# A change to a kernel

A Trainium2 kernel in raw Bass. Each change is traced through the code before it is run; then its result is given, and at the end why.

## The inputs

The reference program's inputs, by name, type and shape:

~~~text
x: float32 [8, 100, 2048]
ctx_4096: float32 [8, 722, 2048]
g_xattn: float32 [1]
g_ffn: float32 [1]
L0_ffn_qweight: int32 [2048, 1536]
L0_ffn_weight_scale: float32 [2048, 1]
L0_ffn_weight_zero_point: float32 [2048, 1]
L0_ffn_bias: float32 [2048]
~~~

## The kernel

This version passes the check below. Parts that the changes do not touch are left out, as marked.

~~~python
from contextlib import ExitStack
import concourse.bass as bass
from concourse import mybir
F32 = mybir.dt.float32
F32R = mybir.dt.float32r
F16 = mybir.dt.float16
I32 = mybir.dt.int32
U16 = mybir.dt.uint16
ALU = mybir.AluOpType
ACT = mybir.ActivationFunctionType
AX = mybir.AxisListType
EPS = 1e-5
X_SCALE = 256.0
BIAS16 = 1024 + 32
def flamingo_block(nc, x, ctx_in, g_xattn, g_ffn, qweight, wscale, wzero, wbias, out):
    B, R, D = x.shape
    K = ctx_in.shape[1]
    N, WP = qweight.shape
    P = 128
    CH = D // P
    GW = K // 2
    assert K % 2 == 0 and GW <= 512 and R <= P
    ROWS = [P, P, GW - 2 * P] * 2
    FIRST = [0, P, 2 * P, GW, GW + P, GW + 2 * P]
    NT = len(ROWS)
    NCH = D // 512
    G4 = D // 4
    LAST = B - 1
    RING = 5
    AHEAD = 3
    MW = GW + GW % 2
    NB = N // 512
    MT = -(-B * R // P)
    MROWS = [min(P, B * R - m * P) for m in range(MT)]
    RT = 4
    EARLY = (LAST * R) // P
    TAIL = MROWS[-1]
    STRIPS = P // 32
    assert TAIL <= 32 and CH % STRIPS == 0 and EARLY == MT - 2
    with ExitStack() as stack:
        def sb(name, shape, dt=F32):
            return stack.enter_context(nc.sbuf_tensor(name, shape, dt))
        def psum(name, shape):
            return stack.enter_context(nc.psum_tensor(name, shape, F32))
# ... lines 45 to 55 stand in the diff
        xa = sb("xa", [P, D])
        xres = sb("xres", [P, D])
        rows = sb("rows", [P, D])
        E = sb("E", [P, 2, GW])
        pT = sb("pT", [P, NT, R])
        ident = sb("ident", [P, P])
        ident16 = sb("ident16", [P, P], F16)
        fold = sb("fold", [P, 32])
        stats = sb("stats", [P, 2, NCH, 6])
        mr = sb("mr", [P, 2, 2])
        ln = sb("ln", [P, 2, 4])
        half = sb("half", [P, 1])
        soft = sb("soft", [P, 2, 4])
        cent = sb("cent", [P, 2])
        rsum = sb("rsum", [P, 2])
        rs_all = sb("rs_all", [P, MT])
        gates = sb("gates", [P, 2])
        tg = sb("tg", [P, 3])
        def region(par, t, n=1):
            return raw[:, par, t:t + n, :].rearrange("p t d -> p (t d)")
        wraw = [region(0, k)[:, 0:WP].bitcast(I32) for k in range(2)]
        unp = [region(0, 2)[:, k * 1024:(k + 1) * 1024].bitcast(U16).rearrange("p (j g) -> p j g", j=4) for k in range(2)]
        WT = [region(0, 3, 2).bitcast(F16).rearrange("p (c n) -> p c n", c=CH),
# ... lines 79 to 87 stand in the diff
        pv = [psum(f"pv{n}", [P, 512]) for n in range(NCH)]
        T = [psum(f"T{k}", [P, 512]) for k in range(2)] + pv[0:2]
        ACC = [S[:, 0, :], S[:, 1, :]] + [b[:, :] for b in pv]
        NA = len(ACC)
        s_raw = [[sem(f"s_raw{p}{t}") for t in range(NT)] for p in range(2)]
        s_xa0 = sem("s_xa0")
        s_xa = sem("s_xa")
        s_xres = sem("s_xres")
        s_gate = sem("s_gate")
        s_x1out = sem("s_x1out")
# ... lines 98 to 103 stand in the diff
        s_id0 = sem("s_id0")
        s_id = sem("s_id")
        s_half = sem("s_half")
        s_tanh = sem("s_tanh")
        s_turned = [sem(f"s_turned{k}") for k in range(4)]
        s_free = [sem(f"s_free{k}") for k in range(4)]
# ... lines 110 to 117 left out
        s_pvt = sem("s_pvt")
        s_pv = sem("s_pv")
# ... lines 120 to 126 left out
        s_q = sem("s_q")
        s_mid = sem("s_mid")
        s_rows = sem("s_rows")
        s_rs = sem("s_rs")
        s_hi = sem("s_hi")
        s_u1 = sem("s_u1")
        s_u = sem("s_u")
        s_tg = sem("s_tg")
        s_k = sem("s_k")
        s_consts = sem("s_consts")
# ... lines 137 to 139 left out
        s_wn = sem("s_wn")
        s_wt = [sem(f"s_wt{k}") for k in range(RT)]
        s_y = sem("s_y")
        s_acc = sem("s_acc")
        s_e1 = sem("s_e1")
        s_e2 = sem("s_e2")
        s_mul = sem("s_mul")
# ... lines 147 to 154 stand in the diff
        fill("q", 0, 4)
        fill("S", 0, 2 * CH)
        fill("q", 1, 4)
# ... lines 158 to 181 stand in the diff
            def load_ctx(b, t):
                sp.dma_start(raw[0:ROWS[t], b % 2, t, :], ctx_in[b, FIRST[t]:FIRST[t] + ROWS[t], :]).then_inc(s_raw[b % 2][t], 16)
            sp.dma_start(xa[0:R, :], x[0]).then_inc(s_xa0, 16)
            for t in range(NT):
                load_ctx(0, t)
            for k, g in enumerate((g_xattn, g_ffn)):
                sp.dma_start(gates[:, k:k + 1], g.partition_broadcast(P)).then_inc(s_gate, 16)
            for t in range(NT):
                load_ctx(1, t)
            for b in range(2, B):
                for t in range(NT):
                    if t < NT - 1:
                        sp.wait_ge(s_pvt, (b - 2) * (NT - 1) + t + 1)
# ... lines 195 to 217 stand in the diff
                if nb == 0 and m == EARLY:
                    sp.wait_ge(s_x1out, 16 * B)
# ... lines 220 to 248 stand in the diff
        @block.gpsimd
        def _(pool):
            pool.memset(ident[:, :], 0.0).then_inc(s_id0, 1)
            pool.memset(ident16[:, :], 0.0).then_inc(s_id0, 1)
            pool.memset(half[:, :], -0.5).then_inc(s_half, 1)
            pool.wait_ge(s_id0, 2)
            for m in (ident, ident16):
                pool.affine_select(out=m[:, :], in_=m[:, :], compare_op=ALU.not_equal, fill=1.0,
                                   base=0, pattern=[[-1, P]], channel_multiplier=1).then_inc(s_id, 1)
            pool.memset(fold[:, :], 0.0).then_inc(s_fold, 1)
            for k in range(STRIPS):
                pool.wait_ge(s_fold, k + 1)
                pool.affine_select(out=fold[:, :], in_=fold[:, :], compare_op=ALU.not_equal, fill=1.0,
# ... lines 262 to 264 left out
            def rstd(k, b):
# ... lines 266 to 270 left out
                pool.tensor_scalar(vt, mr[0:R, k, 1:2], EPS, None, ALU.add).then_inc(s_var, 1)
                pool.wait_ge(s_var, q + 1)
                pool.tensor_tensor(y0, vt, half[0:R, :], ALU.pow).then_inc(s_pow, 1)
                pool.wait_ge(s_pow, q + 1)
                pool.tensor_tensor(a, y0, y0, ALU.mult).then_inc(s_nt, 1)
                pool.wait_ge(s_nt, q * 3 + 1)
                pool.tensor_tensor(a, a, vt, ALU.mult).then_inc(s_nt, 1)
                pool.wait_ge(s_nt, q * 3 + 2)
                pool.tensor_scalar(c, a, -0.5 * to, 1.5 * to, ALU.mult, ALU.add).then_inc(s_nt, 1)
                pool.wait_ge(s_nt, q * 3 + 3)
                pool.tensor_tensor(mr[0:R, k, 1:2], y0, c, ALU.mult).then_inc(s_rstd[k], 1)
            def next_x(b):
                f = bank("q", b - 1, 3)
                pool.wait_ge(s_turned[f[0]], f[1] + 1)
                pool.dma_start(xa[0:R, :], x[b]).then_inc(s_xa, 16)
            def x1_out(i):
                pool.wait_ge(s_x1, i * NCH + NCH)
# ... lines 288 to 294 stand in the diff
                pool.dma_start(xres[0:R, :], x[i]).then_inc(s_xres, 16)
            rstd(0, 0)
            pool.dma_start(xres[0:R, :], x[0]).then_inc(s_xres, 16)
            next_x(1)
            rstd(0, 1)
            for i in range(B):
                if i + 2 < B:
                    next_x(i + 2)
                if i >= 1:
                    x1_out(i - 1)
                    rstd(1, i - 1)
# ... lines 306 to 315 stand in the diff
            def copied(kind, i, f, dst, src, **how):
                k, u = bank(kind, i, f)
                act.wait_ge(s_turned[k], u + 1)
                act.activation(dst, src(T[k]), ACT.Copy, **how).then_inc(s_free[k], 1)
            def queries(b):
                for f in range(4):
                    k, u = bank("q", b, f)
                    act.wait_ge(s_turned[k], u + 1)
                    act.activation(qT[:, 0, 4 * f:4 * f + 4, :], T[k][:, 0:4 * R].rearrange("p (c r) -> p c r", r=R),
                                   ACT.Copy).then_inc(s_qhi, 1)
            def context(b):
                for f in range(2 * CH):
                    k, u = bank("S", b, f)
                    act.wait_ge(s_turned[k], u + 1)
                    act.activation(khi[:, (b * 2 * CH + f) % RING, 0:GW], T[k][:, 0:GW], ACT.Copy).then_inc(s_khi, 1)
            def exps(b):
                if b >= 1:
                    k, u = bank("P", b - 1, 1)
                    act.wait_ge(s_turned[k], u + 1)
                act.wait_ge(s_nmax, b + 1)
                act.activation(E[0:R, :, :], S[0:R, :, 0:GW], ACT.Exp, bias=soft[0:R, b % 2, 0:1],
                               accum_out=soft[0:R, b % 2, 1:2]).then_inc(s_exp, 1)
            def probs(b):
                for f in range(2):
                    k, u = bank("P", b, f)
# ... lines 341 to 352 stand in the diff
                    copied("W", n, f, WT[nb % 2][:, 8 * f:8 * f + 8, rt * P:(rt + 1) * P],
# ... lines 354 to 369 stand in the diff
                    act.wait_ge(s_y, nb * MT)
                act.wait_ge(s_strips, nb + 1)
                act.activation(parts, ACC[(nb * MT + MT - 1) % NA][:, :], ACT.Copy).then_inc(s_parts, 1)
            queries(0)
            context(0)
            act.wait_ge(s_gate, 32)
            act.activation(tg[:, 0:2], gates[:, :], ACT.Tanh).then_inc(s_tanh, 1)
            exps(0)
            queries(1)
# ... lines 379 to 403 stand in the diff
                        weights_dma(n)
        @block.vector
        def _(dve):
            def row_stats(k, b, src):
                for c in range(NCH):
                    dve.bn_stats(stats[0:R, k, c, :], src[0:R, c * 512:(c + 1) * 512]).then_inc(s_stat[k], 1)
                dve.wait_ge(s_stat[k], b * NCH + NCH)
                dve.bn_aggr(mr[0:R, k, :], stats[0:R, k, :, :].rearrange("p a b -> p (a b)")).then_inc(s_aggr[k], 1)
            def ln1_stats(b):
# ... lines 413 to 416 left out
                row_stats(0, b, xa)
            def ln1_norm(b):
                dve.wait_ge(s_rstd[0], b + 1)
                dve.tensor_scalar(xa[0:R, :], xa[0:R, :], mr[0:R, 0, 0:1], mr[0:R, 0, 1:2], ALU.subtract,
                                  ALU.mult).then_inc(s_q, 1)
# ... lines 422 to 424 left out
            def coef(b):
# ... lines 426 to 430 left out
                dve.tensor_scalar(soft[0:R, b % 2, 3:4], soft[0:R, b % 2, 2:3], tg[0:R, 0:1], None, ALU.mult).then_inc(s_coef, 1)
            def residual(i):
                dve.wait_ge(s_xres, 16 * i + 16)
                dve.wait_ge(s_coef, i + 1)
                for n in range(NCH):
                    dve.wait_ge(s_pv, i * NCH + n + 1)
                    piece = xres[0:R, n * 512:(n + 1) * 512]
                    dve.scalar_tensor_tensor(out=piece, in0=pv[n][0:R, :], scalar=soft[0:R, i % 2, 3:4], in1=piece,
                                             op0=ALU.mult, op1=ALU.add).then_inc(s_x1, 1)
            def ln2_stats(i):
                dve.wait_ge(s_x1, i * NCH + NCH)
# ... lines 442 to 449 stand in the diff
            def ln2_scale(i):
                dve.wait_ge(s_mid, i + 1)
                dve.wait_ge(s_rstd[1], i + 1)
# ... lines 453 to 474 stand in the diff
                for j, w in ((0, 0), (2, 1), (3, 2)):
# ... lines 476 to 490 stand in the diff
                if j == 0:
                    dve.wait_ge(s_consts, 2)
                    dve.wait_ge(s_rsin[0], 16)
                if nb == 0 and m == EARLY:
                    dve.wait_ge(s_rsin[1], 16 * (MT - EARLY))
                dve.wait_ge(s_x1t[j % 4], 16 * (j // 4) + 16)
                dve.scalar_tensor_tensor(out=t[0:r, :], in0=cB[0:r, cols], scalar=rs_all[0:r, m:m + 1], in1=t[0:r, :],
                                         op0=ALU.mult, op1=ALU.add).then_inc(s_e1, 1)
                dve.wait_ge(s_e1, j + 1)
                dve.tensor_tensor(t[0:r, :], t[0:r, :], bB[0:r, cols], ALU.add).then_inc(s_e2, 1)
            def after(j):
                nb, m = divmod(j, MT)
                r, cols, o = MROWS[m], slice(nb * 512, (nb + 1) * 512), ot[j % 4]
                if j >= 4:
                    dve.wait_ge(s_out[j % 4], 16 * (j // 4))
                dve.wait_ge(s_y, j + 1)
                dve.tensor_tensor(o[0:r, :], ACC[j % NA][0:r, :], scB[0:r, cols], ALU.mult).then_inc(s_mul, 1)
                dve.wait_ge(s_mul, j + 1)
                dve.wait_ge(s_e2, j + 1)
                dve.tensor_tensor(o[0:r, :], o[0:r, :], x1t[j % 4][0:r, :], ALU.add).then_inc(s_o, 1)
            def queries_lo(b):
                for f in range(4):
                    k, u = bank("q", b, f)
                    dve.wait_ge(s_qhi, 4 * b + f + 1)
                    dve.tensor_tensor(qT[:, 1, 4 * f:4 * f + 4, :], T[k][:, 0:4 * R].rearrange("p (c r) -> p c r", r=R),
                                      qT[:, 0, 4 * f:4 * f + 4, :].bitcast(F32), ALU.subtract).then_inc(s_free[k], 1)
            def context_lo(b, between):
                for f in range(2 * CH):
                    if f in between:
                        between[f]()
                    k, u = bank("S", b, f)
                    slot = (b * 2 * CH + f) % RING
                    dve.wait_ge(s_khi, b * 2 * CH + f + 1)
                    dve.tensor_tensor(klo[:, slot, 0:GW], T[k][:, 0:GW], khi[:, slot, 0:GW].bitcast(F32),
                                      ALU.subtract).then_inc(s_free[k], 1)
# ... lines 526 to 529 left out
            queries_lo(0)
# ... lines 531 to 533 left out
            dve.tensor_scalar(tg[:, 2:3], tg[:, 1:2], 1.0 / X_SCALE, None, ALU.mult).then_inc(s_tg, 1)
            dve.wait_ge(s_tg, 1)
            queries_lo(1)
            for i in range(B):
                if i >= 1:
                    residual(i - 1)
                if i < LAST:
                    context_lo(i + 1, {})
                    row_max(i + 1)
                if i >= 1:
                    ln2_stats(i - 1)
                    ln2_center(i - 1)
                if i + 2 < B:
# ... lines 547 to 584 stand in the diff
            def turn(kind, i, f, blocks):
                k, u = bank(kind, i, f)
                if u >= 1:
                    pe.wait_ge(s_free[k], u)
                for dst, src, n in blocks:
                    last = pe.transpose(dst(T[k]), src, ident[0:n, 0:n])
                last.then_inc(s_turned[k], 1)
            def written(kind, i, f):
                k, u = bank(kind, i, f)
# ... lines 594 to 602 stand in the diff
                    if f < 2 * CH:
                        g, c = divmod(f, CH)
                        if c == 0:
                            for t in range(3):
                                pe.wait_ge(s_raw[b % 2][3 * g + t], 16 * (b // 2) + 16)
                        if b >= 2 and f in (2, 3):
                            pe.wait_ge(s_x1, (b - 2) * NCH + f - 1)
                        turn("S", b, f, [(lambda s, t=t: s[:, t * P:t * P + ROWS[t]],
                                          raw[0:ROWS[t], b % 2, 3 * g + t, c * P:(c + 1) * P], ROWS[t]) for t in range(3)])
                    if f >= AHEAD:
                        e = f - AHEAD
                        g, c = divmod(e, CH)
                        slot = (b * 2 * CH + e) % RING
                        if e == 0:
                            if b >= 1:
                                pe.wait_ge(s_exp, b)
                            for d in range(2, 4):
                                written("q", b, d)
                        pe.wait_ge(s_khi, b * 2 * CH + e + 1)
                        for h in range(2):
                            pe.matmul(S[0:R, g, 0:MW], qT[:, h, c, :], khi[:, slot, :], start=(c == 0 and h == 0), stop=False)
                        written("S", b, e)
                        last = pe.matmul(S[0:R, g, 0:MW], qT[:, 0, c, :], klo[:, slot, :], start=False, stop=(c == CH - 1))
                last.then_inc(s_scores, 1)
            def probs(b):
                pe.wait_ge(s_exp, b + 1)
# ... lines 629 to 639 stand in the diff
                        last = pe.matmul(pv[n][0:R, :], pT[0:ROWS[t], t, :], raw[0:ROWS[t], b % 2, t, n * 512:(n + 1) * 512],
                                         start=(t == 0), stop=(t == NT - 1))
                        if t == NT - 1:
# ... lines 643 to 653 stand in the diff
                    k, u = bank("W", n, f)
                    pe.wait_ge(s_free[k], u)
                    for c in range(8 * f, 8 * f + 8):
                        q, gb = divmod(c, G4 // P)
# ... lines 658 to 677 stand in the diff
                    pe.wait_ge(s_x1, LAST * NCH + j - 1)
# ... lines 679 to 698 stand in the diff
            def add_strips(nb):
                j = nb * MT + MT - 1
                pe.wait_ge(s_parts, nb + 1)
                pe.matmul(ACC[j % NA][0:TAIL, :], fold[:, 0:TAIL], parts, start=True, stop=True).then_inc(s_y, 1)
            pe.wait_ge(s_id, 2)
            pe.wait_ge(s_fold, 1 + STRIPS)
            pe.wait_ge(s_pad, 2)
# ... lines 706 to 729 stand in the diff
                        multiply(nb, m)
                    else:
                        add_strips(nb)
_INS = ["x", "ctx_4096", "g_xattn", "g_ffn", "L0_ffn_qweight", "L0_ffn_weight_scale", "L0_ffn_weight_zero_point", "L0_ffn_bias"]
def kernel(**inputs):
# ... lines 735 to 739 left out
    for name in _INS:
        a = np.ascontiguousarray(inputs[name])
        arrays[f"in_{name}"] = a
        args.append(nc.dram_tensor(f"in_{name}", a.shape, mybir.dt.from_np(a.dtype), kind="ExternalInput").ap())
    shape = np.asarray(inputs["x"]).shape
    args.append(nc.dram_tensor("out_y", shape, F32, kind="ExternalOutput").ap())
# ... lines 746 to 748 left out
~~~

## The check

Each version is built for the chip and then run in the instruction-level simulator with its race detector on. The run must end, and the outputs must be finite and agree with the reference within bounds. A version can fail by a data race, a semaphore race, a deadlock, NaN or inf, wrong values, a read of memory that it has not written, or a refusal by the build. The simulator fills memory that was never written with NaN and refuses most reads of bytes that still belong to an earlier tile.

## Change 1, to the kernel above

~~~diff
--- before.py
+++ after.py
@@ -45,11 +45,13 @@
         def sem(name):
             return stack.enter_context(nc.semaphore(name))
         x1_dram = nc.dram_tensor("x1_scratch", (B, R, D), F32, kind="Internal").ap()
+        rows_dram = nc.dram_tensor("rows_scratch", (B * R, D), F32, kind="Internal").ap()
         rs_dram = nc.dram_tensor("rs_scratch", (B * R, 1), F32, kind="Internal").ap()
         x1_rows = x1_dram.rearrange("b r d -> (b r) d")
         out_rows = out.rearrange("b r n -> (b r) n")
         raw = sb("raw", [P, 2, NT, D])
-        xT = sb("xT", [P, 2, CH, B * R], F16)
+        extra = sb("extra", [P, 6, D])
+        xT_tail = sb("xT_tail", [P, 2, CH, 32], F16)
         qT = sb("qT", [P, 2, CH, R], F32R)
         khi = sb("khi", [P, RING, MW], F32R)
         klo = sb("klo", [P, RING, MW], F32R)
@@ -79,9 +81,10 @@
               region(1, 2, 2).bitcast(F16).rearrange("p (c n) -> p c n", c=CH)]
         wn = [xa[:, k * 1024:(k + 1) * 1024].bitcast(F16) for k in range(2)]
         parts = E[:, :, :].rearrange("p g k -> p (g k)")[:, 0:512]
-        scB = region(0, 5)
-        bB = region(1, 0)
-        cB = region(1, 1)
+        scB, bB, cB = (extra[:, 2 + k, :] for k in range(3))
+        xrow = [xa, extra[:, 5, :]]
+        xT = [b.bitcast(F16).rearrange("p (h c r) -> p h c r", h=2, c=CH)
+              for b in (extra[:, 0, :], extra[:, 1, :], region(0, 5), region(1, 0), region(1, 1), xres[:, :])] + [xT_tail]
         x1t = [region(1, 4)[:, k * 512:(k + 1) * 512] for k in range(4)]
         ot = [region(1, 5)[:, k * 512:(k + 1) * 512] for k in range(4)]
         S = psum("S", [P, 2, 512])
@@ -98,6 +101,8 @@
         s_rsout = sem("s_rsout")
         s_rsin = [sem(f"s_rsin{k}") for k in range(2)]
         s_w = [sem(f"s_w{k}") for k in range(2)]
+        s_rowsout = sem("s_rowsout")
+        s_xrow = [sem(f"s_xrow{k}") for k in range(2)]
         s_scB, s_bB, s_cB = sem("s_scB"), sem("s_bB"), sem("s_cB")
         s_x1t = [sem(f"s_x1t{k}") for k in range(4)]
         s_out = [sem(f"s_out{k}") for k in range(4)]
@@ -147,8 +152,8 @@
         s_o = sem("s_o")
         FILL = {}
         fills = [0] * len(T)
-        def fill(kind, i, n):
-            for f in range(n):
+        def fill(kind, i, n, first=0):
+            for f in range(first, first + n):
                 k = f % 4 if kind == "S" else f % 2
                 FILL[kind, i, f] = k, fills[k]
                 fills[k] += 1
@@ -158,24 +163,31 @@
         for i in range(B):
             if i < LAST:
                 fill("S", i + 1, 2 * CH)
-            else:
-                fill("W", 0, 2)
-                fill("W", 1, 2)
             fill("P", i, 2)
-            if i == LAST:
-                fill("W", 2, 2)
-                fill("W", 3, 2)
-            if i >= 1:
-                fill("x", i - 1, 4)
             if i + 2 < B:
                 fill("q", i + 2, 4)
-        fill("x", LAST, 4)
+            elif i < LAST:
+                fill("x", 0, 4)
+                fill("x", 1, 4)
+                fill("W", 0, 2)
+        fill("W", 1, 2)
+        fill("x", 2, 4)
+        for n in range(2, RT + 1):
+            fill("W", n, 2)
+        fill("x", 3, 4)
+        fill("x", 4, 2)
+        fill("W", RT + 1, 2)
+        fill("x", 4, 2, 2)
+        fill("W", RT + 2, 2)
+        fill("x", 5, 4)
+        fill("x", 6, 1)
+        fill("W", RT + 3, 2)
         def bank(kind, i, f):
             return FILL[kind, i, f]
         def w_tiles_after(nb, m):
-            if nb == 0:
-                return [RT + 2 + m] if RT + 2 + m < 2 * RT else []
-            return [(nb + 1) * RT + m] if nb + 1 < NB and m < RT else []
+            return [(nb + 1) * RT + m] if nb >= 1 and nb + 1 < NB and m < RT else []
+        def batches_for(m):
+            return -(-min(B * R, (m + 1) * P) // R)
         block = stack.enter_context(nc.Block())
         @block.sync
         def _(sp):
@@ -195,23 +207,23 @@
                     else:
                         sp.wait_ge(s_pv, (b - 2) * NCH + NCH)
                     load_ctx(b, t)
+                if b == 3:
+                    sp.dma_start(scB, wscale.rearrange("n o -> (n o)").partition_broadcast(P)).then_inc(s_scB, 16)
+                    sp.dma_start(bB, wbias.partition_broadcast(P)).then_inc(s_bB, 16)
+                    sp.dma_start(cB, wzero.rearrange("n o -> (n o)").partition_broadcast(P)).then_inc(s_cB, 16)
             def load_w(n):
+                if n >= 2:
+                    sp.wait_ge(s_u, n - 1)
                 sp.dma_start(wraw[n % 2], qweight[n * P:(n + 1) * P, :]).then_inc(s_w[n % 2], 16)
-            for n in range(2):
-                sp.wait_ge(s_pvt, (LAST - 1) * (NT - 1) + n + 1)
-                load_w(n)
-            for n in range(2, RT):
-                sp.wait_ge(s_u, n - 1)
-                load_w(n)
-            sp.wait_ge(s_pv, (LAST - 1) * NCH + NCH)
-            sp.dma_start(scB[:, :], wscale.rearrange("n o -> (n o)").partition_broadcast(P)).then_inc(s_scB, 16)
-            sp.wait_ge(s_pvt, LAST * (NT - 1) + 1)
-            sp.dma_start(bB[:, :], wbias.partition_broadcast(P)).then_inc(s_bB, 16)
-            sp.wait_ge(s_pvt, LAST * (NT - 1) + 2)
-            sp.dma_start(cB[:, :], wzero.rearrange("n o -> (n o)").partition_broadcast(P)).then_inc(s_cB, 16)
-            for n in range(RT, RT + 4):
-                sp.wait_ge(s_u, n - 1)
-                load_w(n)
+            def load_rows(m):
+                if m == 0:
+                    k, u = bank("q", LAST, 3)
+                    sp.wait_ge(s_turned[k], u + 1)
+                elif m >= 2:
+                    k, u = bank("x", m - 2, 3)
+                    sp.wait_ge(s_turned[k], u + 1)
+                sp.wait_ge(s_rowsout, 16 * batches_for(m))
+                sp.dma_start(xrow[m % 2][0:MROWS[m], :], rows_dram[m * P:m * P + MROWS[m], :]).then_inc(s_xrow[m % 2], 16)
             def load_x1(j):
                 nb, m = divmod(j, MT)
                 r = MROWS[m]
@@ -220,29 +232,45 @@
                 if j >= 4:
                     sp.wait_ge(s_o, j - 3)
                 sp.dma_start(x1t[j % 4][0:r, :], x1_rows[m * P:m * P + r, nb * 512:(nb + 1) * 512]).then_inc(s_x1t[j % 4], 16)
-            sp.wait_ge(s_pv, B * NCH)
+            load_rows(0)
+            load_rows(1)
+            for n in range(2):
+                sp.wait_ge(s_pvt, (LAST - 1) * (NT - 1) + n + 1)
+                load_w(n)
+            load_rows(2)
+            load_w(2)
+            load_w(3)
+            load_rows(3)
+            load_w(RT)
+            load_w(RT + 1)
+            load_rows(4)
+            load_w(RT + 2)
             sp.wait_ge(s_rsout, 16 * LAST)
             sp.dma_start(rs_all[:, 0:EARLY], rs_dram[0:EARLY * P, :].rearrange("(m p) o -> p (m o)", p=P),
                          allow_slow_non_contiguous=True).then_inc(s_rsin[0], 16)
+            sp.wait_ge(s_pv, B * NCH)
             sp.wait_ge(s_x1out, 16 * LAST)
             for j in range(4):
                 load_x1(j)
+            load_w(RT + 3)
+            load_rows(5)
+            load_rows(6)
+            sp.wait_ge(s_rsout, 16 * B)
+            for k in range(EARLY, MT):
+                sp.dma_start(rs_all[0:MROWS[k], k:k + 1], rs_dram[k * P:k * P + MROWS[k], :],
+                             allow_slow_non_contiguous=True).then_inc(s_rsin[1], 16)
             for nb in range(NB):
                 for m in range(MT):
                     j = nb * MT + m
                     r = MROWS[m]
-                    if nb == 0 and m == 1:
-                        sp.wait_ge(s_rsout, 16 * B)
-                        for k in range(EARLY, MT):
-                            sp.dma_start(rs_all[0:MROWS[k], k:k + 1], rs_dram[k * P:k * P + MROWS[k], :],
-                                         allow_slow_non_contiguous=True).then_inc(s_rsin[1], 16)
                     sp.wait_ge(s_o, j + 1)
                     sp.dma_start(out_rows[m * P:m * P + r, nb * 512:(nb + 1) * 512], ot[j % 4][0:r, :]).then_inc(s_out[j % 4], 16)
                     if j + 4 < NB * MT:
                         load_x1(j + 4)
+                    if nb == 0 and m in (4, 6):
+                        load_w(2 * RT + (m - 4) // 2)
                     for n in w_tiles_after(nb, m):
                         if n + 2 < NB * RT:
-                            sp.wait_ge(s_u, n + 1)
                             load_w(n + 2)
             for k in range(4):
                 sp.wait_ge(s_out[k], 16 * len(range(k, NB * MT, 4)))
@@ -288,7 +316,12 @@
                 pool.dma_start(x1_dram[i], xres[0:R, :]).then_inc(s_x1out, 16)
             def rs_out(i):
                 pool.wait_ge(s_rs, i + 1)
+                if i == LAST:
+                    pool.wait_ge(s_rsout, 16 * LAST)
                 pool.dma_start(rs_dram[i * R:(i + 1) * R, :], rsum[0:R, i % 2:i % 2 + 1]).then_inc(s_rsout, 16)
+            def rows_out(i):
+                pool.wait_ge(s_rows, i + 1)
+                pool.dma_start(rows_dram[i * R:(i + 1) * R, :], rows[0:R, :]).then_inc(s_rowsout, 16)
             def next_xres(i):
                 pool.wait_ge(s_x1out, 16 * i)
                 pool.wait_ge(s_mid, i)
@@ -306,10 +339,12 @@
                 if i + 2 < B:
                     rstd(0, i + 2)
                 if i >= 1:
+                    next_xres(i)
+                    rows_out(i - 1)
                     rs_out(i - 1)
-                    next_xres(i)
             x1_out(LAST)
             rstd(1, LAST)
+            rows_out(LAST)
             rs_out(LAST)
         @block.scalar
         def _(act):
@@ -341,12 +376,19 @@
                     act.wait_ge(s_turned[k], u + 1)
                     act.activation(pT[:, 3 * f:3 * f + 2, :], T[k][:, 0:2 * R].rearrange("p (t r) -> p t r", r=R), ACT.Copy)
                     act.activation(pT[0:ROWS[2], 3 * f + 2, :], T[k][0:ROWS[2], 2 * R:3 * R], ACT.Copy).then_inc(s_free[k], 1)
-            def rows_hi(b):
-                for f in range(4):
-                    k, u = bank("x", b, f)
+            def rows_hi(m, half):
+                if m == 5:
+                    act.wait_ge(s_x1out, 16 * B)
+                r = MROWS[m]
+                for f in (2 * half, 2 * half + 1):
+                    k, u = bank("x", m, f)
                     act.wait_ge(s_turned[k], u + 1)
-                    act.activation(xT[:, 0, 4 * f:4 * f + 4, b * R:(b + 1) * R],
-                                   T[k][:, 0:4 * R].rearrange("p (c r) -> p c r", r=R), ACT.Copy).then_inc(s_hi, 1)
+                    act.activation(xT[m][:, 0, 4 * f:4 * f + 4, :], T[k][:, :].rearrange("p (c r) -> p c r", r=r),
+                                   ACT.Copy).then_inc(s_hi, 1)
+            def tail_hi():
+                k, u = bank("x", MT - 1, 0)
+                act.wait_ge(s_turned[k], u + 1)
+                act.activation(xT[MT - 1][:, 0, :, :], T[k][:, :].rearrange("p (c r) -> p c r", r=TAIL), ACT.Copy).then_inc(s_hi, 1)
             def weights(n):
                 nb, rt = divmod(n, RT)
                 for f in range(2):
@@ -354,16 +396,13 @@
                            lambda t: t[:, :].bitcast(F16).rearrange("p (c n) -> p c n", n=P), bias=-float(BIAS16))
             def weights_dma(n):
                 nb, rt = divmod(n, RT)
-                if n >= RT + 2:
-                    act.wait_ge(s_wt[(n - 2) % RT], 16 * ((n - 2) // RT))
+                if n >= 2 * RT + 2:
+                    act.wait_ge(s_wt[(n - 2) % RT], 16 * ((n - 2) // RT - 1))
                 act.wait_ge(s_u, n + 1)
                 act.activation(wn[n % 2], unp[n % 2].rearrange("p j g -> p (j g)").bitcast(F16), ACT.Copy,
                                bias=-float(BIAS16)).then_inc(s_wn, 1)
-                if n == RT:
-                    act.wait_ge(s_pvt, LAST * (NT - 1) + 4)
-                if nb >= 2:
-                    act.wait_ge(s_y, (nb - 1) * MT)
-                act.wait_ge(s_wn, n - RT + 1)
+                act.wait_ge(s_y, (nb - 1) * MT)
+                act.wait_ge(s_wn, n - 2 * RT + 1)
                 act.dma_start_transpose(WT[nb % 2][:, :, rt * P:(rt + 1) * P], wn[n % 2]).then_inc(s_wt[rt], 16)
             def strips(nb):
                 if nb >= 1:
@@ -379,25 +418,33 @@
             for i in range(B):
                 if i < LAST:
                     context(i + 1)
-                else:
-                    weights(0)
-                    weights(1)
-                probs(i)
-                if i < LAST:
+                    probs(i)
                     exps(i + 1)
-                else:
-                    weights(2)
-                    weights(3)
-                if i >= 1:
-                    rows_hi(i - 1)
                 if i + 2 < B:
                     queries(i + 2)
-            weights_dma(RT)
-            weights_dma(RT + 1)
-            for nb in range(NB):
+            for m in range(2):
+                for h in range(2):
+                    rows_hi(m, h)
+            weights(0)
+            probs(LAST)
+            weights(1)
+            for h in range(2):
+                rows_hi(2, h)
+            for n in range(2, RT + 1):
+                weights(n)
+            for h in range(2):
+                rows_hi(3, h)
+            rows_hi(4, 0)
+            weights(RT + 1)
+            rows_hi(4, 1)
+            weights(RT + 2)
+            for h in range(2):
+                rows_hi(5, h)
+            tail_hi()
+            strips(0)
+            weights(RT + 3)
+            for nb in range(1, NB):
                 for m in range(MT):
-                    if nb == 0 and m == 3:
-                        rows_hi(LAST)
                     if m == MT - 2:
                         strips(nb)
                     for n in w_tiles_after(nb, m):
@@ -442,8 +489,7 @@
                 row_stats(1, i, xres)
             def ln2_center(i):
                 if i >= 1:
-                    k, u = bank("x", i - 1, 3)
-                    dve.wait_ge(s_turned[k], u + 1)
+                    dve.wait_ge(s_rowsout, 16 * i)
                 dve.wait_ge(s_aggr[1], i + 1)
                 dve.tensor_scalar(rows[0:R, :], xres[0:R, :], mr[0:R, 1, 0:1], None, ALU.subtract, ALU.add,
                                   accum_out=cent[0:R, i % 2:i % 2 + 1]).then_inc(s_mid, 1)
@@ -453,22 +499,29 @@
                 dve.tensor_scalar(rows[0:R, :], rows[0:R, :], mr[0:R, 1, 1:2], None, ALU.mult).then_inc(s_rows, 1)
                 if i >= 2:
                     dve.wait_ge(s_rsout, 16 * (i - 1))
-                dve.tensor_scalar(rsum[0:R, i % 2:i % 2 + 1], cent[0:R, i % 2:i % 2 + 1], mr[0:R, 1, 1:2], None, ALU.mult).then_inc(s_rs, 1)
-            def rows_lo(b):
-                for f in range(4):
-                    k, u = bank("x", b, f)
-                    dve.wait_ge(s_hi, 4 * b + f + 1)
-                    hi, lo = (xT[:, h, 4 * f:4 * f + 4, b * R:(b + 1) * R] for h in range(2))
-                    dve.tensor_tensor(lo, T[k][:, 0:4 * R].rearrange("p (c r) -> p c r", r=R), hi, ALU.subtract).then_inc(s_free[k], 1)
+                dve.tensor_scalar(rsum[0:R, i % 2:i % 2 + 1], cent[0:R, i % 2:i % 2 + 1], mr[0:R, 1, 1:2], -1.0, ALU.mult,
+                                  ALU.mult).then_inc(s_rs, 1)
+            def rows_lo(m, half):
+                r = MROWS[m]
+                for f in (2 * half, 2 * half + 1):
+                    k, u = bank("x", m, f)
+                    dve.wait_ge(s_hi, 4 * m + f + 1)
+                    hi, lo = (xT[m][:, h, 4 * f:4 * f + 4, :] for h in range(2))
+                    dve.tensor_tensor(lo, T[k][:, :].rearrange("p (c r) -> p c r", r=r), hi, ALU.subtract).then_inc(s_free[k], 1)
+            def tail_lo():
+                k, u = bank("x", MT - 1, 0)
+                dve.wait_ge(s_hi, 4 * (MT - 1) + 1)
+                hi, lo = (xT[MT - 1][:, h, :, :] for h in range(2))
+                dve.tensor_tensor(lo, T[k][:, :].rearrange("p (c r) -> p c r", r=TAIL), hi, ALU.subtract).then_inc(s_free[k], 1)
             def unpack(n):
                 dve.wait_ge(s_w[n % 2], 16 * (n // 2) + 16)
                 if n == 0:
                     dve.wait_ge(s_pvt, (LAST - 1) * (NT - 1) + 3)
-                if 2 <= n < RT + 2:
+                if 2 <= n < 2 * RT + 2:
                     k, u = bank("W", n - 2, 1)
                     dve.wait_ge(s_turned[k], u + 1)
-                elif n >= RT + 2:
-                    dve.wait_ge(s_wn, n - 2 - RT + 1)
+                elif n >= 2 * RT + 2:
+                    dve.wait_ge(s_wn, n - 2 - 2 * RT + 1)
                 p = wraw[n % 2].bitcast(U16).rearrange("p (g w h) -> p g w h", w=3, h=2)
                 dve.tensor_scalar(unp[n % 2][:, 1, :], p[:, :, 0, 0], 6, 63, ALU.logical_shift_right,
                                   ALU.bitwise_and).then_inc(s_u1, 1)
@@ -476,15 +529,15 @@
                     dve.tensor_scalar(unp[n % 2][:, j, :], p[:, :, w, 0], 63, 0x6400, ALU.bitwise_and, ALU.bitwise_or)
                 dve.wait_ge(s_u1, n + 1)
                 dve.tensor_scalar(unp[n % 2][:, 1, :], unp[n % 2][:, 1, :], 0x6400, None, ALU.bitwise_or).then_inc(s_u, 1)
-            def constants():
+            def scale_and_bias():
                 dve.wait_ge(s_scB, 16)
-                dve.tensor_scalar(scB[:, :], scB[:, :], tg[:, 2:3], None, ALU.mult).then_inc(s_k, 1)
+                dve.tensor_scalar(scB, scB, tg[:, 2:3], None, ALU.mult).then_inc(s_k, 1)
+                dve.wait_ge(s_bB, 16)
+                dve.tensor_scalar(bB, bB, tg[:, 1:2], None, ALU.mult).then_inc(s_consts, 1)
+            def shares():
                 dve.wait_ge(s_cB, 16)
-                dve.tensor_scalar(cB[:, :], cB[:, :], -1.0, 32.0, ALU.mult, ALU.add).then_inc(s_k, 1)
-                dve.wait_ge(s_bB, 16)
-                dve.tensor_scalar(bB[:, :], bB[:, :], tg[:, 1:2], None, ALU.mult).then_inc(s_consts, 1)
-                dve.wait_ge(s_k, 2)
-                dve.tensor_tensor(cB[:, :], cB[:, :], scB[:, :], ALU.mult).then_inc(s_consts, 1)
+                dve.wait_ge(s_k, 1)
+                dve.scalar_tensor_tensor(out=cB, in0=cB, scalar=32.0, in1=scB, op0=ALU.subtract, op1=ALU.mult).then_inc(s_consts, 1)
             def before(j):
                 nb, m = divmod(j, MT)
                 r, cols, t = MROWS[m], slice(nb * 512, (nb + 1) * 512), x1t[j % 4]
@@ -547,38 +600,57 @@
                     ln1_stats(i + 2)
                 if i < LAST:
                     coef(i + 1)
-                else:
-                    unpack(2)
-                if i >= 1:
-                    ln2_scale(i - 1)
+                    if i >= 1:
+                        ln2_scale(i - 1)
                 if i + 2 < B:
                     ln1_norm(i + 2)
-                if i == LAST - 1:
+                    queries_lo(i + 2)
+                elif i < LAST:
+                    rows_lo(0, 0)
+                    rows_lo(0, 1)
+                    scale_and_bias()
                     unpack(0)
+                    rows_lo(1, 0)
                     unpack(1)
-                if i == LAST:
-                    unpack(3)
-                if i >= 1:
-                    rows_lo(i - 1)
-                if i + 2 < B:
-                    queries_lo(i + 2)
+                    rows_lo(1, 1)
+            unpack(2)
+            rows_lo(2, 0)
+            ln2_scale(LAST - 1)
+            rows_lo(2, 1)
+            unpack(3)
+            shares()
             unpack(RT)
-            unpack(RT + 1)
             residual(LAST)
             ln2_stats(LAST)
             ln2_center(LAST)
-            constants()
             ln2_scale(LAST)
+            rows_lo(3, 0)
+            rows_lo(3, 1)
+            unpack(RT + 1)
             before(0)
-            for nb in range(NB):
+            rows_lo(4, 0)
+            before(1)
+            after(0)
+            rows_lo(4, 1)
+            unpack(RT + 2)
+            before(2)
+            after(1)
+            before(3)
+            after(2)
+            unpack(RT + 3)
+            rows_lo(5, 0)
+            rows_lo(5, 1)
+            tail_lo()
+            for j in range(3, MT):
+                before(j + 1)
+                after(j)
+            for nb in range(1, NB):
                 for m in range(MT):
                     j = nb * MT + m
                     for n in w_tiles_after(nb, m):
                         unpack(n)
                     if j + 1 < NB * MT:
                         before(j + 1)
-                    if nb == 0 and m == 2:
-                        rows_lo(LAST)
                     after(j)
         @block.tensor
         def _(pe):
@@ -594,9 +666,10 @@
                 pe.wait_ge(s_free[k], u + 1)
             def at(j, width, r=P):
                 return lambda t: t[0:r, j * width:(j + 1) * width]
-            def queries(b):
-                pe.wait_ge(s_q, b + 1)
-                for f in range(4):
+            def queries(b, fills=range(4)):
+                if 0 in fills:
+                    pe.wait_ge(s_q, b + 1)
+                for f in fills:
                     turn("q", b, f, [(at(j, R), xa[0:R, (4 * f + j) * P:(4 * f + j + 1) * P], R) for j in range(4)])
             def scores(b):
                 for f in range(2 * CH + AHEAD):
@@ -629,11 +702,11 @@
                 for f in range(2):
                     turn("P", b, f, [(at(t, R, ROWS[t]), E[0:R, f, t * P:t * P + ROWS[t]], R) for t in range(3)])
             def attend(b, between={}):
-                for f in range(2):
-                    written("P", b, f)
                 for t in range(NT):
                     if t in between:
                         between[t]()
+                    if t % 3 == 0:
+                        written("P", b, t // 3)
                     for n in range(NCH):
                         if t == 0 and b >= 1:
                             pe.wait_ge(s_x1, (b - 1) * NCH + n + 1)
@@ -643,11 +716,14 @@
                             last.then_inc(s_pv, 1)
                     if t < NT - 1:
                         last.then_inc(s_pvt, 1)
-            def normed(b):
-                pe.wait_ge(s_rows, b + 1)
-                for f in range(4):
-                    turn("x", b, f, [(at(j, R), rows[0:R, 4 * gb * P + q:4 * (gb + 1) * P:4], R)
-                                     for j in range(4) for q, gb in [divmod(4 * f + j, G4 // P)]])
+            def normed(m, fills):
+                r = MROWS[m]
+                if 0 in fills:
+                    pe.wait_ge(s_xrow[m % 2], 16 * (m // 2) + 16)
+                for f in fills:
+                    n = 512 // r
+                    turn("x", m, f, [(at(j, r), xrow[m % 2][0:r, 4 * gb * P + q:4 * (gb + 1) * P:4], r)
+                                     for j in range(n) for q, gb in [divmod(n * f + j, G4 // P)]])
             def weights(n):
                 pe.wait_ge(s_u, n + 1)
                 for f in range(2):
@@ -658,20 +734,19 @@
                         last = pe.transpose(T[k][:, :].bitcast(F16)[:, (c % 8) * P:(c % 8 + 1) * P],
                                             unp[n % 2][:, q, gb * P:(gb + 1) * P].bitcast(F16), ident16[:, :])
                     last.then_inc(s_turned[k], 1)
-            def multiply(nb, m):
+            def multiply(nb, m, between={}):
                 j = nb * MT + m
                 r = MROWS[m]
                 if m == 0:
-                    if nb == 0:
-                        for f in range(2):
-                            written("W", RT - 1, f)
-                    else:
+                    for f in range(2):
+                        if nb < 2:
+                            written("W", nb * RT + RT - 1, f)
+                    if nb >= 2:
                         for k in range(RT):
-                            pe.wait_ge(s_wt[k], 16 * nb)
-                if nb == 0 and m in (0, EARLY - 1):
-                    b = {0: LAST - 2, EARLY - 1: LAST - 1}[m]
+                            pe.wait_ge(s_wt[k], 16 * (nb - 1))
+                if nb == 0:
                     for f in (2, 3):
-                        written("x", b, f)
+                        written("x", m, f)
                 if j < 2:
                     pe.wait_ge(s_exp, B)
                 elif j < NA:
@@ -679,20 +754,21 @@
                 else:
                     pe.wait_ge(s_mul, j - NA + 1)
                 for c in range(CH):
+                    if c in between:
+                        between[c]()
                     for h in range(2):
-                        last = pe.matmul(ACC[j % NA][0:r, :], xT[:, h, c, m * P:m * P + r], WT[nb % 2][:, c, :],
+                        last = pe.matmul(ACC[j % NA][0:r, :], xT[m][:, h, c, :], WT[nb % 2][:, c, :],
                                          start=(c == 0 and h == 0), stop=(c == CH - 1 and h == 1))
                 last.then_inc(s_y, 1)
             def multiply_tail(nb):
                 j = nb * MT + MT - 1
                 if nb == 0:
-                    for f in (2, 3):
-                        written("x", LAST, f)
+                    written("x", MT - 1, 0)
                 pe.wait_ge(s_mul, j - NA + 1)
                 for c in range(0, CH, STRIPS):
                     for h in range(2):
                         for k in range(STRIPS):
-                            last = pe.matmul(ACC[j % NA][32 * k:32 * k + TAIL, :], xT[:, h, c + k, (MT - 1) * P:(MT - 1) * P + TAIL],
+                            last = pe.matmul(ACC[j % NA][32 * k:32 * k + TAIL, :], xT[MT - 1][:, h, c + k, :],
                                              WT[nb % 2][:, c + k, :], start=(c == 0 and h == 0),
                                              stop=(c == CH - STRIPS and h == 1), tile_position=(0, 32 * k))
                 last.then_inc(s_strips, 1)
@@ -706,24 +782,27 @@
             queries(0)
             scores(0)
             queries(1)
-            for i in range(B):
-                if i < LAST:
-                    scores(i + 1)
+            for i in range(LAST):
+                scores(i + 1)
+                probs(i)
+                if i + 2 < B:
+                    attend(i, {4: lambda: queries(i + 2, (0, 1)), 5: lambda: queries(i + 2, (2, 3))})
                 else:
-                    weights(0)
-                    weights(1)
-                probs(i)
-                if i == 0:
-                    attend(i, {5: lambda: queries(2)})
-                elif i + 2 < B:
-                    attend(i, {4: lambda: normed(i - 1), 5: lambda: queries(i + 2)})
-                elif i < LAST:
-                    attend(i, {4: lambda: normed(i - 1)})
-            attend(LAST, {3: lambda: weights(2), 4: lambda: weights(3), 5: lambda: normed(LAST - 1)})
-            for nb in range(NB):
+                    attend(i, {1: lambda: normed(0, (0, 1)), 2: lambda: normed(0, (2, 3)),
+                               3: lambda: normed(1, (0, 1)), 4: lambda: normed(1, (2, 3)), 5: lambda: weights(0)})
+            probs(LAST)
+            attend(LAST, {1: lambda: weights(1), 2: lambda: normed(2, (0, 1)), 3: lambda: normed(2, (2, 3)),
+                          4: lambda: weights(2), 5: lambda: weights(3)})
+            multiply(0, 0, {8: lambda: weights(RT)})
+            multiply(0, 1, {5: lambda: normed(3, (0, 1)), 11: lambda: normed(3, (2, 3))})
+            multiply(0, 2, {3: lambda: normed(4, (0, 1)), 7: lambda: weights(RT + 1), 11: lambda: normed(4, (2, 3))})
+            multiply(0, 3, {8: lambda: weights(RT + 2)})
+            multiply(0, 4, {3: lambda: normed(5, (0, 1)), 8: lambda: normed(5, (2, 3)), 13: lambda: normed(6, (0,))})
+            multiply_tail(0)
+            multiply(0, 5, {8: lambda: weights(RT + 3)})
+            add_strips(0)
+            for nb in range(1, NB):
                 for m in range(MT):
-                    if nb == 0 and m == 3:
-                        normed(LAST)
                     if m == MT - 2:
                         multiply_tail(nb)
                     if m < MT - 1:
~~~

### Trace

1. Diff walk.
 - Buffers: `xT` becomes seven tiles, in `extra[0]`, `extra[1]`, region(0,5), region(1,0), region(1,1), `xres` and `xT_tail`. `scB/bB/cB` move to `extra[2..4]`, and `xrow` is `xa` and `extra[5]`.
 - New `rows_dram`, `s_rowsout`, `s_xrow[2]`.
 - The fill table is reordered. SP gets `load_rows` and a new `load_w` order.
 - Pool gets `rows_out`, and `next_xres` comes before `rs_out`.
 - ACT: `rows_hi(m, half)`, `tail_hi`, weights 4..7 through PE.
 - DVE: `rows_lo`, `tail_lo`, `shares`, negated `rsum`, new order.
 - PE: split `queries`, `normed(m, fills)`, `between` in `multiply`, and a later `written("P")`.

2. Shapes. `fill("x", 6, 1)` makes MT 7. `tail_hi` views 512 columns as c×TAIL, so TAIL = 32 with CH = 16. Hence D = 2048 and B·R = 800; B = 8, R = 100 gives EARLY = 700//128 = 5 = MT−2. A 2048-wide scale row gives N = 2048, NB = 4, 16 weight tiles.

3. Space. Old `xT` was 2·16·800·2 = 51200 B per partition. New: `extra` 49152 + `xT_tail` 2·16·32·2 = 2048, again 51200. The SBUF total does not move. Each region as F16 has 4096 = 2·16·128 elements, so the views fit.

4. Does the fill table match PE? Table from i=6: S7, P6, x0, x1, W0, P7, W1, x2, W2, W3, W4, x3, x4(0,1), W5, x4(2,3), W6, x5, x6, W7. PE: attend(6) issues normed 0, 1 and weights 0; then probs(7); attend(7) issues W1, x2, W2, W3; the multiplies issue W4, x3, x4a, W5, x4b, W6, x5, x6, W7. Identical. ACT's tail runs in the same order. `s_hi` reaches 4m+f+1, and the tail is 25. Each `s_free[k]` has one open fill at a time, because `turn` waits for it, so mixed ACT and DVE increments stay ordered.

5. Does the moved `written("P", b, t // 3)` lose anything? At t=3 it waits on P f1, before `pT[..., 3]` is read. By then x0 f1 may have reused bank 1, but its `turn` already waited for that same release. Closed.

6. Reused bytes.
 - `load_rows(0)` into `xa` waits for q7 f3 turned and `s_rowsout` 32; rows 0..127 need batches 0 and 1.
 - m=3 waits 96, m=4 waits 112, m=5 and 6 wait 128. Reuse of `xrow` waits on x(m−2) f3 turned.
 - region(0,5) is written after x2 is turned, which PE does after attend(6).
 - region(1,0), region(1,1) and WT[1] = region(1,2..3) are written from fills turned inside `multiply`, after attend(7). Matmuls complete in program order according to the Trainium skill's TensorE page, so `s_turned` covers those reads.
 - WT[0] = region(0,3..4) is written from W0, turned after attend(6)'s t=4 matmuls.

7. `xres` as xT[5]: who may still use it? `x1_out(7)` is covered by `act.wait_ge(s_x1out, 16 * B)`. DVE's `ln2_center(7)` reads it, but x5 can only be turned after `load_rows(5)`, which waits `s_rowsout` 128, which follows `s_rows` 8. Ordered.

8. `wn` lies over `xa`, where x6 was loaded. `weights_dma(8)` first runs after `tail_hi`, which waited for x6 turned. For n=10, `s_wt[0]` ≥ 16·(8//4−1) = 16, which is tile 8. `s_wn` ≥ n−7 matches. WT[0] reuse waits `s_y` 7, every multiply of block 0. PE at nb=2 waits 16.

9. DVE around i=6. `rows_lo(0,*)` comes before `unpack(0)`, which needs `s_pvt` 33 (attend(6), t=2). PE gets there after normed(0) fills 2,3, which need only rows_lo(0,0). `weights(0)` at t=5 needs unpack(0) and the x1 releases, both reached without attend(6) ending. residual(6) then follows. No cycle.

10. After i=7. unpack(2) needs W0 turned and `load_w(2)`, issued after `load_rows(2)` (x0 turned, 64). `rows_lo(2,0)` precedes `ln2_scale(6)`, but x2 needs only batches 0..3. unpack(4) needs W2 turned at attend(7) t=4, freed by rows_lo(2,1). `multiply(0,0)` at c=8 needs `s_u` 5, and that unpack precedes residual(7). Fine.

11. Block 0.
 - `normed(4)` needs rowsout 112, from `ln2_scale(6)`. `weights(5)` needs `s_u` 6 and rows_lo(4,0), which follows `before(0)`.
 - Is `before(0)`'s data reachable? SP issues load_x1(0) after load_w(6) (`s_u` 5), `s_rsout` 112, `s_pv` 32 and `s_x1out` 112; none needs W5.
 - `after(0)` needs multiply 0; `after(1)` and `after(2)` come after the multiplies whose inserts use only earlier DVE work. unpack(7) needs load_w(7), `s_u` 6, issued before SP's output loop.
 - x5 fills 2,3 need rows_lo(5,0), after unpack(7); x6 needs rows_lo(5,1). `multiply_tail` waits `s_mul` 1 and x6 written.
 - load_x1(4) follows `s_o` 1, ahead of `before(4)`. `s_rsin[1]` 32 comes from two DMAs, both required.
 - load_w(8) and load_w(9) come at m=4 and 6, with `s_u` 7 and 8; unpack(8) and unpack(9) follow in block 1.

12. PSUM. j=0,1 use S after `s_exp` 8; j=2..5 use pv after `s_x1` 29..32; T0 and T1 are separate banks. The tail on S0 waits for `after(0)`, and `add_strips` waits for ACT's read.

13. `rows` handshake: `ln2_center(i)` waits `s_rowsout` 16·i, so one rows DMA is in flight and partial increments cannot mix. For `s_rsout`, DVE's wait 16·(i−1) can find two DMAs open, and completion is not FIFO. Is it newly exposed? The wait line is untouched, and `rs_out` already followed `s_rs` in the same way before; only its place after `next_xres` moved. SP's 112 is now protected by the Pool wait before the last one. The DVE wait remains a small residual risk.

14. Values. Old cB = (32−z)·s, new cB = (z−32)·s, with `rsum` multiplied by −1.0: the product is the same. `s_consts` reaches 2 (bB, then cB); `s_k` ≥ 1 orders scB. Operands are SBUF fp32 with immediates, legal. Tail transposes: 16 blocks of 32 columns with q, gb = divmod(j, 4), the weight's own column order.

15. Weighing. No certain fault appears. The riskiest new access is `rows_hi(5)` over `xres`, closed by `act.wait_ge(s_x1out, 16 * B)` with the `s_rowsout` wait in `load_rows(5)`. The next risks are a cycle in the dense block 0 order, where none was found, and the `s_rsout` count. The forecast is that the version passes.

Verdict before the run: it passes the check (chance of passing: 83 in 100).

### Result

The version passed the check. It also gave the right result on a Trainium2 chip.

## Why change 1 passed

A near version failed with a semaphore race:

~~~text
SemaphoreRace: Pool (I-619) increments semaphore 117:s_rsout from 112 to 128 and is not ordered after SP (I-171)'s wait for it >= 112, which can be met by Pool (I-601) (incremented it to 112) and also by this update: on hardware the wait may pass after either.
~~~

From that version to this one:

~~~diff
--- before.py
+++ after.py
@@ -317,4 +317,6 @@
             def rs_out(i):
                 pool.wait_ge(s_rs, i + 1)
+                if i == LAST:
+                    pool.wait_ge(s_rsout, 16 * LAST)
                 pool.dma_start(rs_dram[i * R:(i + 1) * R, :], rsum[0:R, i % 2:i % 2 + 1]).then_inc(s_rsout, 16)
             def rows_out(i):
~~~

The place that could break most easily is SP's `sp.wait_ge(s_rsout, 16 * LAST)`, a wait for 112. It should mean that the seven DMAs of `rs_out(0)` to `rs_out(6)` have landed before `rs_all[:, 0:EARLY]` is loaded. `rs_out(7)` adds to the same semaphore. A DMA's 16 increments come from engines that finish independently, so with two DMAs open a value of 112 need not mean that the earlier one is done. That rule is in the Trainium skill's DMA page, and the message reports the same fault.

The near version lacked `if i == LAST: pool.wait_ge(s_rsout, 16 * LAST)`. Its message names the update from 112 to 128 as able to meet the wait for 112. With the line, Pool issues the last DMA only once the count is 112, so only the first seven can meet SP's wait.

In the kernel before the change, `rs_out(i - 1)` came before `next_xres(i)`. `residual(7)` waits for that `xres` DMA, and the last row sums depend on `residual(7)`. So `rs_out(7)` likely followed the completion of `rs_out(6)`, by the page's strongly ordered increment. The change puts `next_xres(i)` first and loses that chain, and the added wait replaces it. That account of the old protection is an inference, not run.

The trace in hindsight. Step 13 decided it: SP's 112 is "protected by the Pool wait before the last one", which the near run confirms.

Step 13 is false where it says the DVE wait "can find two DMAs open". Before `ln2_scale(i)`, `ln2_center(i)` waits for `s_rowsout` 16·i, the completion of `rows_out(i-1)`, which Pool issued after `rs_out(i-2)`. By the strongly ordered increment on all 16 SWDGE engines, `rs_out(i-2)` has then landed, so only `rs_out(i-1)` can be open. The "small residual risk" closes in the code.

Step 13 also says "only its place after `next_xres` moved", without seeing that this move likely dropped the old protection. The pass settles the doubt in step 15 about a cycle in block 0.

To carry over. When a change moves a DMA past another on the same queue, check whether a later wait on that other DMA was what kept two increments of one semaphore apart, and whether an explicit wait now replaces it.
